# A change to a kernel

A Trainium2 kernel in raw Bass. Each change is traced through the code before it is run; then its result is given, and at the end why.

## The inputs

From the reference program:

~~~python
kernel_name = 'mk_seq_preln_d4_jaxref_r8_30f0a4'
~~~

The reference program's inputs, by name, type and shape:

~~~text
L0_attn_x: float32 [16, 256, 128]
L0_attn_gamma: float32 [128]
L0_attn_w_q: float32 [128, 1024]
L0_attn_w_kv: float32 [128, 2048]
L0_attn_null_kv: float32 [16, 4, 64]
L0_attn_q_scale: float32 [64]
L0_attn_k_scale: float32 [64]
L0_attn_w_out: float32 [1024, 128]
L0_ffn_w1: float32 [128, 512]
L0_ffn_b1: float32 [512]
L0_ffn_w2: float32 [512, 128]
L0_ffn_b2: float32 [128]
L1_attn_Wc_down: float32 [128, 64]
L1_attn_Wq_up: float32 [64, 128]
L1_attn_Wkv_up: float32 [64, 16]
L1_attn_Wc_proj: float32 [128, 128]
L1_ffn_w1_w: float32 [512, 128]
L1_ffn_w1_s: float32 [512]
L1_ffn_w2_w: float32 [512, 128]
L1_ffn_w2_s: float32 [512]
L1_ffn_h1_w: float32 [512, 512]
L1_ffn_h1_s: float32 [512]
L1_ffn_h2_w: float32 [512, 512]
L1_ffn_h2_s: float32 [512]
L1_ffn_w3_w: float32 [128, 512]
L1_ffn_w3_s: float32 [128]
L2_attn_W_qkv: float32 [128, 3072]
L2_attn_b_qkv: float32 [3072]
L2_attn_W_out: float32 [1024, 128]
L2_attn_b_out: float32 [128]
L2_ffn_gate_w: float32 [8, 128]
L2_ffn_gate_b: float32 [8]
L2_ffn_w1: float32 [8, 512, 128]
L2_ffn_b1: float32 [8, 512]
L2_ffn_w2: float32 [8, 128, 512]
L2_ffn_b2: float32 [8, 128]
L3_attn_w_in: float32 [384, 128]
L3_attn_b_in: float32 [384]
L3_attn_w_out: float32 [128, 128]
L3_attn_b_out: float32 [128]
L3_ffn_W_r: float32 [128, 128]
L3_ffn_W_k: float32 [128, 128]
L3_ffn_W_v: float32 [128, 128]
L3_ffn_mu_r: float32 [128]
L3_ffn_mu_k: float32 [128]
~~~

## The kernel

This version passes the check below. Parts that the changes do not touch are left out, as marked.

~~~python
from contextlib import ExitStack
import numpy as np
import concourse.bass as bass
from concourse import mybir
ALU = mybir.AluOpType
ACT = mybir.ActivationFunctionType
F32 = mybir.dt.float32
F32R = mybir.dt.float32r
BF16 = mybir.dt.bfloat16
X = mybir.AxisListType.X
NSEQ = 16
NT = 2 * NSEQ
# ... lines 13 to 23 left out
class Port:
    def __init__(self, eng, own):
        self.e, self.seen, self.own, self.n = eng, {}, own, 0
    def wait_ge(self, sem, n):
        if n > self.seen.get(id(sem), 0):
            self.seen[id(sem)] = n
            self.e.wait_ge(sem, n)
    def step(self, ins):
        ins.then_inc(self.own, 1)
        self.n += 1
        return self.n
# ... lines 35 to 56 stand in the diff
    def full_of(self, *name):
        return self.full[self.table[name][0]]
    def out_of(self, *name):
        return self.out[self.table[name][0]]
# ... lines 61 to 80 left out
class Wide:
    def __init__(self, K, s, kind, loads=()):
        self.K, self.s, self.kind = K, s, kind
        self.causal = kind == 0
        if kind == 0:
            first, last, unit = 8, 9, 24
            self.tk = {"qk": 0, "turn": 6, "mx": 9, "v": 12, "mT": 15, "st": 17, "pv": 19, "OT": 22, "out": 23}
        else:
            first, last, unit = 6, 5, 16
            self.tk = {"turn": 0, "v": 2, "mx": 4, "mT": 6, "st": 8, "pv": 10, "OT": 13, "out": 15}
        self.apart = (self.tk["st"] - self.tk["mx"]) // 4
# ... lines 92 to 98 left out
        sb = K.scratch
        self.zT = [sb(f"zT{s}_{i}", [128, 512], F32R) for i in range(3)]
# ... lines 101 to 104 left out
        self.OT = [sb(f"OT{s}_{i}", [128, 2, 256], F32) for i in range(2)]
# ... lines 106 to 108 left out
        self.P = [sb(f"P{s}_{i}", [128, self.w], F32) for i in range(6)]
        self.O = [sb(f"O{s}_{i}", [128, 2, 256], F32) for i in range(3)]
        self.rs = [sb(f"rs{s}_{i}", [128, 2, 2], F32) for i in range(2)]
        self.hi_in, self.ones, self.op, self.z_hi, self.kb_in = (
            K.sem(f"{n}{s}") for n in ("hi_in", "ones", "op", "z_hi", "kb_in"))
        if kind == 0:
# ... lines 115 to 123 left out
            self.sqs, self.unitq, self.nul, self.pnull, self.rec, self.m_sm, self.nvs_in, self.snl = (
                K.sem(f"{n}{s}") for n in ("sqs", "unitq", "nul", "pnull", "rec", "m_sm", "nvs_in", "snl"))
        else:
# ... lines 127 to 129 left out
            self.bo_in, self.one_in = (K.sem(f"{n}{s}") for n in ("bo_in", "one_in"))
        K.end_scratch()
    G, AC = (0, 1, 2, 3, 4, 5, 6), (7,)
    def y(self, b):
        return "y", self.s, b
# ... lines 135 to 140 left out
    def part(self, name, k):
        n = k - self.tk.get(name, 99)
        return n if 0 <= n < {"qk": 2, "turn": 2, "mx": 2, "st": 2, "pv": 2}.get(name, 1) else None
# ... lines 144 to 154 left out
        K = self.K
        ps = K.ps.take(pe, self.G, "beff")
# ... lines 157 to 162 left out
        K, z = self.K, self.zT[b % 3]
# ... lines 164 to 168 left out
        K, s, z = self.K, self.s, self.z[(2 * b + 1 if self.kind == 0 else b) % len(self.z)]
# ... lines 170 to 185 left out
    def pe_unit(self, pe, b, u, k):
        K, s, g, kind = self.K, self.s, 4 * b + u, self.kind
        zT, QH, QL, KH, KL = self.zT[b % 3], self.QH[g % 4], self.QL[g % 4], self.KH[g % 4], self.KL[g % 4]
# ... lines 189 to 218 left out
        if self.part("mT", k) is not None:
            ps = K.ps.take(pe, self.G, "mT", s, g)
            nm = K.nm[g % 2]
            if kind == 0:
                pe.wait_ge(self.m_sm, g + 1)
            else:
                for h in range(4):
                    pe.wait_ge(*K.ps.read("mx", s, g, h))
# ... lines 227 to 239 left out
        if self.part("OT", k) is not None:
            ps = K.ps.take(pe, self.G, "OT", s, g)
            O = self.O[g % 3]
            for pr in range(2):
                pe.wait_ge(*K.ps.read("pv", s, g, pr))
                for i in range(2):
                    p = K.tr(ps[:, 256 * pr + 128 * i:256 * pr + 128 * i + 128], O[:, i, 128 * pr:128 * pr + 128])
            p.then_inc(K.ps.full_of("OT", s, g), 1)
        if self.part("out", k) is not None:
            y = K.ps.take(pe, self.AC, *self.y(b)) if u == 0 else K.ps.ap(*self.y(b))
            pe.wait_ge(*K.ps.read("OT", s, g))
# ... lines 251 to 261 left out
    def pe_scores(self, pe, n, g_st, g_mx):
        K, s = self.K, self.s
        st = mx = ()
        if g_st is not None:
            st = [K.ps.take(pe, self.G, "st", s, g_st, 2 * n + par) for par in range(2)]
        if g_mx is not None:
            mx = [K.ps.take(pe, self.G, "mx", s, g_mx, 2 * n + par) for par in range(2)]
# ... lines 269 to 283 left out
        K, w = self.K, 128 if n else 256
        pe.wait_ge(K.masks_in, 2)
        for ps in st:
            o = ps[:, :].rearrange("p (a c) -> p a c", c=256)[:, :, 0:128]
            K.acc(o, K.identb[:, :], K.mk[:, 2, :].unsqueeze(1).to_broadcast([128, 2, 128]), start=True)
        for ps in mx:
            o = ps[:, 0:2 * w].rearrange("p (a c) -> p a c", a=2)[:, :, w - 128:w]
            K.acc(o, K.identb[:, :], K.mk[:, 0, :].unsqueeze(1).to_broadcast([128, 2, 128]), start=True)
    def pe_mx0(self, ps, g, n):
        K, KB, QH, KH, u, w = self.K, self.KB, self.QH[g % 4], self.KH[g % 4], g % 4, 128 if n else 256
# ... lines 294 to 297 left out
        for pr in range(2):
            for par in range(2):
                r = slice(64 * par, 64 * par + 64)
                p = K.acc(ps[par][:, w * pr:w * pr + w], self.on[r, :], KB[r, 2 * u + pr, 0:w])
                if pr == 1:
                    p.then_inc(K.ps.full_of("mx", self.s, g, 2 * n + par), 1)
    def pe_mx2(self, ps, g, pr):
        K, QH, KH = self.K, self.QH[g % 4], self.KH[g % 4]
        for qt in range(2):
            for par in range(2):
# ... lines 308 to 310 left out
                if qt == 1:
                    p.then_inc(K.ps.full_of("mx", self.s, g, 2 * pr + par), 1)
    def pe_st(self, ps, g, pr):
        K, kind, u, MT = self.K, self.kind, g % 4, self.MT[g % 2]
# ... lines 315 to 327 left out
    def pe_pv(self, pe, g, u, pr):
        K, s, kind, V = self.K, self.s, self.kind, self.V[g % 4]
        pv = K.ps.take(pe, self.G, "pv", s, g, pr)
# ... lines 331 to 367 left out
        K, kind, e = self.K, self.kind, ac.e
# ... lines 369 to 379 left out
        K, s, e = self.K, self.s, ac.e
# ... lines 381 to 396 left out
    def act_unit(self, ac, b, u, k):
        K, s, g, e, kind = self.K, self.s, 4 * b + u, ac.e, self.kind
# ... lines 399 to 410 left out
        if n is not None:
# ... lines 412 to 415 left out
            if kind == 0:
                ac.wait_ge(K.qs8_in, 1)
                i = e.activation(hi[:, :, :].rearrange("p a c -> p (a c)"), ps[:, :], ACT.Identity, bias=0.0,
                                 scale=K.pc("ks") if n else K.qs8[:, 0:1])
            else:
                for pr in range(2):
                    i = e.activation(hi[:, pr, :], ps[:, 256 * pr:256 * pr + 256], ACT.Identity,
                                     bias=K.pc("a2_bk" if n else "a2_bq", 2 * u + pr))
# ... lines 424 to 437 left out
        if self.part("mT", k) is not None:
            ps = K.ps.ap("mT", s, g)
            if g >= 2:
                ac.wait_ge(*K.ps.filled("pv" if kind == 0 else "st", s, g - 2, 1 if kind == 0 else 3))
# ... lines 442 to 447 left out
        if n is not None:
            for h in (2 * n, 2 * n + 1):
                at = 4 * g + h
                if at >= 6:
                    ac.wait_ge(*K.ps.filled("pv", s, (at - 6) // 4, (at - 6) % 4 // 2))
                ac.wait_ge(*K.ps.filled("st", s, g, h))
                e.activation(self.P[at % 6][:, :], K.ps.ap("st", s, g, h)[:, 0:self.w], ACT.Exp, bias=0.0,
                             scale=1.0 if kind == 0 else 0.125).then_inc(K.ps.out_of("st", s, g, h), 1)
        if self.part("OT", k) is not None:
            if g >= 2:
                ac.wait_ge(*self.out_done(g - 2))
            ac.wait_ge(*K.ps.filled("OT", s, g))
            e.activation(self.OT[g % 2][:, :, :].rearrange("p a c -> p (a c)"), K.ps.ap("OT", s, g)[:, :],
                         ACT.Copy).then_inc(K.ps.out_of("OT", s, g), 1)
    def dve(self, dv):
        K, e = self.K, dv.e
# ... lines 464 to 479 left out
        K, s, e = self.K, self.s, dv.e
# ... lines 481 to 509 left out
    def dve_unit(self, dv, b, u, k):
        K, s, g, e, kind = self.K, self.s, 4 * b + u, dv.e, self.kind
        n = self.part("qk", k - 1)
        if n is not None:
            at = 2 * g + n
            dv.wait_ge(*K.ps.read("qk", s, g, n))
            e.tensor_reduce(self.ss[g % 4][:, 8 * n:8 * n + 8], self.sqr[at % 3][:, :].rearrange("p (a c) -> p a c", c=64),
                            X, ALU.add).then_inc(self.sqs, 1)
# ... lines 518 to 535 left out
        if n is not None:
            if kind == 0:
                self.dve_mx0(dv, g, n)
            else:
                nm = K.nm[g % 2]
# ... lines 541 to 543 left out
                for par in range(2):
                    ps = K.ps.ap("mx", s, g, 2 * n + par)
                    dv.wait_ge(*K.ps.filled("mx", s, g, 2 * n + par))
                    e.tensor_reduce(nm[:, :, 64 * par + n], ps[:, :].rearrange("p (t c) -> p t c", t=2), X, ALU.max,
                                    negate=True).then_inc(K.ps.out_of("mx", s, g, 2 * n + par), 1)
# ... lines 549 to 555 left out
    def dve_mx0(self, dv, g, n):
        K, s, e, sm = self.K, self.s, dv.e, self.sm[g % 4]
        w, o = (128, 0) if n else (256, 4)
        for par in range(2):
            ps = K.ps.ap("mx", s, g, 2 * n + par)
            dv.wait_ge(*K.ps.filled("mx", s, g, 2 * n + par))
            e.tensor_reduce(sm[:, o + 2 * par:o + 2 * par + 2], ps[:, 0:2 * w].rearrange("p (a c) -> p a c", a=2), X,
                            ALU.max, negate=True).then_inc(K.ps.out_of("mx", s, g, 2 * n + par), 1)
        if n == 0:
            return
        nm = K.nm[g % 2]
        for j in range(4):
            dv.wait_ge(*K.ps.read("mx", s, g, j))
# ... lines 569 to 583 left out
        K, e, v = self.K, dv.e, self.nvs
# ... lines 585 to 594 left out
    def dve_pv(self, dv, g, pair):
        K, s, e = self.K, self.s, dv.e
        rs, O = self.rs[pair], self.O[g % 3]
        if g >= 3:
            dv.wait_ge(*K.ps.filled("OT", s, g - 3))
        dv.wait_ge(*K.ps.filled("pv", s, g, pair))
        v = K.ps.ap("pv", s, g, pair)[:, 0:260].rearrange("p (a c) -> p a c", c=65)
        n = dv.step(e.reciprocal(rs[:, :, :].rearrange("p t h -> p (t h)"), v[:, :, 64]))
        dv.after(n)
        e.tensor_tensor(O[:, :, 128 * pair:128 * pair + 128].rearrange("p t (h c) -> p t h c", c=64),
                        v[:, :, 0:64].rearrange("p (t h) c -> p t h c", t=2),
                        rs[:, :, :].unsqueeze(3).to_broadcast([128, 2, 2, 64]), ALU.mult).then_inc(
            K.ps.out_of("pv", s, g, pair), 1)
    def dve_null(self, dv, b, u):
        K, s, g, e, ss, sm = self.K, self.s, 4 * b + u, dv.e, self.ss[(4 * b + u) % 4], self.sm[(4 * b + u) % 4]
# ... lines 610 to 624 left out
        e.tensor_reduce(sm[:, 8:16], sm[:, 16:32].rearrange("p (a n) -> p a n", n=2), X, ALU.max, negate=True).then_inc(
            self.snl, 1)
    def pool(self, po):
        K, s, e = self.K, self.s, po.e
# ... lines 629 to 647 left out
    def pool_unit(self, po, g, k):
        K, s, e, ss = self.K, self.s, po.e, self.ss[g % 4]
# ... lines 650 to 659 left out
        if k == self.tk["mx"] + 3:
# ... lines 661 to 671 left out
        K, s = self.K, self.s
# ... lines 673 to 686 left out
class Narrow:
    def __init__(self, K, s, kind, loads=()):
        self.K, self.s, self.kind = K, s, kind
        if kind == 1:
            self.tk = {"zT": 5, "lt": 8, "raw": 11, "kz": 14}
            first = 14
        else:
            self.tk = {"zT": 5, "raw": 8, "v": 9}
            first = 11
        items = []
        for b in range(NSEQ):
            items.append((8 * b, 0, "prep", (b,), max(self.tk.values()) + 1))
            for u in range(4):
                items.append((8 * b + first + 2 * u, 1, "unit", (b, u), 19))
            items.append((8 * b + first + 6 + 21, 2, "final", (b,), 4))
        self.order = ticks(items + [(at, 3, "load", (ld,), ld.parts) for at, ld in loads])
        sb = K.scratch
        self.zT = [sb(f"zT{s}_{i}", [128, 512], F32R) for i in range(2)]
        self.z = [sb(f"z{s}_{i}", [128, 2, 128], F32) for i in range(2)]
        self.qa = [sb(f"qa{s}_{i}", [128, 2, 16, 32], F32R) for i in range(3)]
        self.ka = [sb(f"ka{s}_{i}", [128, 2, 4 if kind == 1 else 16, 32], F32R) for i in range(3)]
# ... lines 708 to 714 stand in the diff
        self.rs = [sb(f"rs{s}_{i}", [128, 8], F32) for i in range(2)]
        self.V = [sb(f"V{s}_{i}", [128, 2, 32 if kind == 1 else 168], F32) for i in range(4)]
        self.z_hi, self.clear, self.hi_in, self.qk8 = (K.sem(f"{n}{s}") for n in ("z_hi", "clear", "hi_in", "qk8"))
        self.v_in, self.masked = K.sem(f"v_in{s}"), K.sem(f"masked{s}")
        if kind == 1:
            self.lt = [sb(f"lt{s}_{i}", [128, 512], F32R) for i in range(2)]
            self.l_hi = K.sem(f"l_hi{s}")
        else:
            self.row = sb(f"row{s}", [1, 640], F32)
# ... lines 724 to 730 stand in the diff
        return b if self.kind == 1 else 4 * b + u
    def pe(self, pe):
        if self.kind == 3:
# ... lines 734 to 742 left out
        K = self.K
        ps = K.ps.take(pe, self.G, "beff3")
        pe.wait_ge(K.wn_in, 16)
        pe.wait_ge(K.par_in, 16)
        pe.e.matmul(ps[0:1, 0:128], K.pc("a3_bv"), K.wN[:, 1, :], start=True, stop=True).then_inc(
            K.ps.full_of("beff3"), 1)
    def pe_prep(self, pe, b, k):
        K, s, kind, zT, tk = self.K, self.s, self.kind, self.zT[b % 2], self.tk
        if k == tk["zT"]:
            ps = K.ps.take(pe, self.G, "zT", s, b)
            pe.wait_ge(K.zs, K.nb[s] + 2 * b + 2)
            for i in range(2):
                p = K.tr(ps[:, 128 * i:128 * i + 128], self.z[b % 2][:, i, :])
            p.then_inc(K.ps.full_of("zT", s, b), 1)
        if kind == 1 and k == tk["lt"]:
            ps = K.ps.take(pe, self.G, "lt", s, b)
            pe.wait_ge(*K.ps.read("zT", s, b))
            K.weights(pe, "s")
            K.mm3(ps[:, 0:256], K.W(K.wS, 1024, 128), (zT[:, 0:256], zT[:, 256:512])).then_inc(
                K.ps.full_of("lt", s, b), 1)
        if kind == 1 and k == tk["raw"]:
            ps = K.ps.take(pe, self.G, "raw", s, b)
            pe.wait_ge(*K.ps.read("lt", s, b))
            lt = self.lt[b % 2]
            for i in range(2):
                p = K.mm3(ps[:, 144 * i:144 * i + 144],
                          (lt[:, 128 * i:128 * i + 128], lt[:, 256 + 128 * i:384 + 128 * i]), K.W(K.wS, 1152, 144))
            p.then_inc(K.ps.full_of("raw", s, b), 1)
        if kind == 1 and k == tk["kz"]:
            self.pe_turn(pe, b, self.ka[b % 3][:, :, :, :], "kz", s, b)
        if kind == 3 and k == tk["raw"]:
# ... lines 774 to 778 left out
            for i in range(2):
                K.acc(ps[:, 256 * i:256 * i + 256], self.row[:, 512:640], self.row[:, 0:256], start=i == 0)
            for i in range(2):
                hi, lo, w = zT[:, 128 * i:128 * i + 128], zT[:, 256 + 128 * i:384 + 128 * i], K.W(K.wS, 0, 256)
                K.acc(ps[:, 256 * i:256 * i + 256], hi, w[0])
                K.acc(ps[:, 256 * i:256 * i + 256], lo, w[0])
                p = K.acc(ps[:, 256 * i:256 * i + 256], hi, w[1])
            p.then_inc(K.ps.full_of("raw", s, b), 1)
        if kind == 3 and k == tk["v"]:
            ps = K.ps.take(pe, self.G, "v", s, b)
            for i in range(2):
                p = K.mm3(ps[:, 128 * i:128 * i + 128],
                          (zT[:, 128 * i:128 * i + 128], zT[:, 256 + 128 * i:384 + 128 * i]), K.W(K.wS, 256, 128))
            p.then_inc(K.ps.full_of("v", s, b), 1)
    def pe_turn(self, pe, b, parts, *name):
        K = self.K
        ps = K.ps.take(pe, self.G, *name)
        pe.wait_ge(*K.ps.read("raw", self.s, b))
        pe.wait_ge(self.qk8, b + 1)
        for i in range(2):
            p = K.tr(ps[:, 128 * i:128 * i + 128], fv(parts[:, i, :, :].rearrange("p h c -> p (h c)")))
        p.then_inc(K.ps.full_of(*name), 1)
    def pe_unit(self, pe, b, u, k):
        K, s, kind, g = self.K, self.s, self.kind, 4 * b + u
        at = self.kz_of(b, u)
        kz, qa, qT, q2 = self.kz[at % len(self.kz)], self.qa[b % 3], self.qT[g % 4], self.q2[g % 4]
        if k == 0:
            if kind == 3:
                self.pe_turn(pe, b, self.ka[b % 3][:, :, 4 * u:4 * u + 4, :], "kz", s, g)
            self.pe_turn(pe, b, qa[:, :, 4 * u:4 * u + 4, :], "qT", s, g)
# ... lines 809 to 816 stand in the diff
        if k == 15:
            V = self.V[b % 4]
            pv = K.ps.take(pe, self.G, "pv", s, g)
            pe.wait_ge(*((self.v_in, b + 1) if kind == 1 else K.ps.read("v", s, b)))
# ... lines 821 to 828 stand in the diff
        if k == 18:
            ps = K.ps.take(pe, self.G, "pT", s, g)
            pe.wait_ge(*K.ps.read("pv", s, g))
            for i in range(2):
                p = K.tr(ps[:, 128 * i:128 * i + 128], self.Ts[g % 3][:, 128 * i:128 * i + 128])
            p.then_inc(K.ps.full_of("pT", s, g), 1)
    def partner(self, b, u, k):
        g = 4 * b + u + k - 7
        return (g // 4, g % 4, 11 - k) if g < 4 * NSEQ else None
    def pe_scores(self, pe, mx, st):
        K, s, kind, todo = self.K, self.s, self.kind, []
        if mx is not None:
# ... lines 841 to 858 stand in the diff
            pe.wait_ge(*K.ps.read("qT", s, g))
        for m in range(2):
            if st is not None:
# ... lines 862 to 877 stand in the diff
            ps = K.ps.take(pe, self.G, "OT", s, b)
            for u in range(4):
                pe.wait_ge(*K.ps.read("pT", s, 4 * b + u))
            for i in range(2):
                p = K.tr(ps[:, 128 * i:128 * i + 128], self.O[b % 3][:, i, :])
            p.then_inc(K.ps.full_of("OT", s, b), 1)
        if k == 3:
            ps = K.ps.take(pe, self.G, *self.y(b))
            pe.wait_ge(*K.ps.read("OT", s, b))
            pe.wait_ge(K.wn_in, 16)
            if self.kind == 3:
                pe.wait_ge(*K.ps.read("beff3"))
                for i in range(2):
                    K.acc(ps[:, 128 * i:128 * i + 128], self.row[:, 512:640], self.row[:, 384:512], start=i == 0)
            for i in range(2):
                p = K.acc(ps[:, 128 * i:128 * i + 128], self.OT[b % 2][:, 128 * i:128 * i + 128],
                          K.wN[:, 0 if self.kind == 1 else 1, :], start=self.kind == 1 and i == 0)
            p.then_inc(K.ps.full_of(*self.y(b)), 1)
    def act(self, ac):
        self.K.stage_free(ac, self.s)
        ac.wait_ge(self.clear, len(self.V) + len(self.qa) + len(self.ka))
# ... lines 899 to 908 left out
        ps = self.K.ps.ap("raw", self.s, b)
# ... lines 910 to 915 left out
    def act_prep(self, ac, b, k):
        K, s, kind, e, tk = self.K, self.s, self.kind, ac.e, self.tk
        if k == tk["zT"]:
            if b >= 2:
                ac.wait_ge(*(K.ps.filled("lt", s, b - 2) if kind == 1 else K.ps.filled("v", s, b - 2)))
            ac.wait_ge(*K.ps.filled("zT", s, b))
            e.activation(self.zT[b % 2][:, 0:256], K.ps.ap("zT", s, b)[:, 0:256], ACT.Copy).then_inc(self.z_hi, 1)
        if kind == 1 and k == tk["lt"]:
            if b >= 2:
                ac.wait_ge(*K.ps.filled("raw", s, b - 2))
            ac.wait_ge(*K.ps.filled("lt", s, b))
            e.activation(self.lt[b % 2][:, 0:256], K.ps.ap("lt", s, b)[:, 0:256], ACT.Copy).then_inc(self.l_hi, 1)
        if k == tk["raw"]:
            if b >= 3:
                ac.wait_ge(*K.ps.filled("q2", s, 4 * (b - 3) + 3))
            ac.wait_ge(*K.ps.filled("raw", s, b))
            rq, rk = self.raw(b)
            for t in range(2):
                e.activation(self.qa[b % 3][:, t, :, 0:8], rq[:, t], ACT.Copy)
# ... lines 935 to 937 left out
            if kind == 1:
                if b >= 4:
                    ac.wait_ge(*K.ps.filled("pv", s, 4 * (b - 4) + 3))
                e.activation(self.V[b % 4][:, :, 0:8],
                             K.ps.ap("raw", s, b)[:, 0:288].rearrange("p (t c) -> p t c", t=2)[:, :, 136:144],
# ... lines 943 to 949 stand in the diff
                ac.wait_ge(*K.ps.filled("pv", s, 4 * (b - 4) + 3))
            ac.wait_ge(*K.ps.filled("v", s, b))
            for t in range(2):
# ... lines 953 to 957 left out
        ac.e.activation(o[:, :], self.K.ps.ap(*name)[:, 0:256], ACT.Copy).then_inc(self.K.ps.out_of(*name), 1)
    def act_unit(self, ac, b, u, k):
        K, s, g, e = self.K, self.s, 4 * b + u, ac.e
# ... lines 961 to 982 stand in the diff
            self.act_turn(ac, self.Ts[g % 3], "pv", s, g)
    def act_final(self, ac, b, k):
        if k == 0:
            if b >= 2:
                ac.wait_ge(*self.K.ps.filled(*self.y(b - 2)))
            self.act_turn(ac, self.OT[b % 2], "OT", self.s, b)
    def dve(self, dv):
        K, e = self.K, dv.e
        K.stage_free(dv, self.s)
        dv.wait_ge(self.clear, len(self.V) + len(self.qa) + len(self.ka))
# ... lines 993 to 1006 left out
    def dve_prep(self, dv, b, k):
        K, s, kind, e, tk = self.K, self.s, self.kind, dv.e, self.tk
# ... lines 1009 to 1021 left out
            e.tensor_tensor(zT[:, 256:512], K.ps.ap("zT", s, b)[:, 0:256], fv(zT[:, 0:256]), ALU.subtract).then_inc(
                K.ps.out_of("zT", s, b), 1)
        if kind == 1 and k == tk["lt"]:
            dv.wait_ge(self.l_hi, b + 1)
            lt = self.lt[b % 2]
            e.tensor_tensor(lt[:, 256:512], K.ps.ap("lt", s, b)[:, 0:256], fv(lt[:, 0:256]), ALU.subtract).then_inc(
                K.ps.out_of("lt", s, b), 1)
        if k == tk["raw"]:
            rq, rk = self.raw(b)
            qa, ka = self.qa[b % 3], self.ka[b % 3]
# ... lines 1032 to 1036 left out
            for t in range(2):
                i = e.tensor_tensor(qa[:, t, :, 8:16], rq[:, t], fv(qa[:, t, :, 0:8]), ALU.subtract)
            i.then_inc(K.ps.out_of("raw", s, b), 1)
# ... lines 1040 to 1050 stand in the diff
            dv.wait_ge(*K.ps.filled("pT", s, g))
            n = dv.step(e.reciprocal(rs[:, :], v[:, :, 8]))
            dv.after(n)
            if b >= 3 and u == 0:
                dv.wait_ge(*K.ps.filled("OT", s, b - 3))
            e.tensor_tensor(self.O[b % 3][:, :, 32 * u:32 * u + 32].rearrange("p t (h c) -> p t h c", c=8),
                            v[:, :, 0:8].rearrange("p (t h) c -> p t h c", t=2),
                            rs[:, :].rearrange("p (t h) -> p t h", t=2).unsqueeze(3).to_broadcast([128, 2, 4, 8]),
                            ALU.mult).then_inc(K.ps.out_of("pT", s, g), 1)
    def dve_final(self, dv, b, k):
        K, e = self.K, dv.e
# ... lines 1062 to 1065 left out
    def pool(self, po):
        K, s, kind, e = self.K, self.s, self.kind, po.e
# ... lines 1068 to 1073 left out
        for q in self.qa:
# ... lines 1075 to 1081 left out
        for name, a, k in self.order:
            if name == "prep":
# ... lines 1084 to 1087 left out
                if k == self.tk["raw"]:
                    qa, ka = self.qa[b % 3], self.ka[b % 3]
                    po.wait_ge(self.clear, len(self.V) + len(self.qa) + len(self.ka))
                    po.wait_ge(self.hi_in, b + 1)
                    e.tensor_copy(ka[:, :, :, 8:16], ka[:, :, :, 0:8])
                    e.tensor_copy(qa[:, :, :, 16:24], qa[:, :, :, 0:8])
                    e.memset(fv(qa[:, :, :, 24:25].rearrange("p t h c -> p (t h) c")), 0.0).then_inc(self.qk8, 1)
            elif name == "unit" and k in (10, 11):
                self.pool_mask(po, 4 * a[0] + a[1], k - 10)
            elif name == "load":
# ... lines 1098 to 1110 stand in the diff
            sp.e.dma_start(self.row[:, 0:384], self.K.t["row3"]).then_inc(self.row_in, 16)
        for name, a, k in self.order:
            if name == "load":
                a[0].sp(sp, k)
class Ffn:
    G = (0, 1, 2, 3, 4, 5, 6, 7)
    def base(self, K, s, items, loads):
        self.K, self.s = K, s
        self.order = ticks(items + [(at, 3, "load", (ld,), ld.parts) for at, ld in loads])
        sb = K.scratch
        self.zT = [sb(f"zT{s}_{i}", [128, 2, 512], F32R) for i in range(3)]
        self.z = [sb(f"z{s}_{i}", [128, 4, 128], F32) for i in range(3)]
        self.yb = [sb(f"yb{s}_{i}", [128, 512], F32) for i in range(3)]
        self.z_hi, self.y_in = K.sem(f"z_hi{s}"), K.sem(f"y_in{s}")
    def y(self, g):
        return "y", self.s, g
# ... lines 1127 to 1173 left out
        K, s = self.K, self.s
# ... lines 1175 to 1186 left out
        K, s = self.K, self.s
        ps = K.ps.take(pe, self.G, "zT", s, g)
# ... lines 1189 to 1193 left out
        K, s = self.K, self.s
# ... lines 1195 to 1199 left out
        K, s, zT = self.K, self.s, self.zT[g % 3]
        dv.wait_ge(self.z_hi, g + 1)
        dv.e.tensor_tensor(zT[:, 1, :], K.ps.ap("zT", s, g)[:, :], fv(zT[:, 0, :]), ALU.subtract).then_inc(
            K.ps.out_of("zT", s, g), 1)
    def pe_out(self, pe, g, yb):
        K = self.K
        ps = K.ps.take(pe, self.G, *self.y(g))
# ... lines 1207 to 1210 left out
        K = self.K
# ... lines 1212 to 1214 left out
    def hidden_buffers(self, K, s, nhr):
        self.hf = [K.scratch(f"hf{s}_{i}", [128, 512], F32) for i in range(6)]
        self.hr = [K.scratch(f"hr{s}_{i}", [128, 2, 2, 512], F32R) for i in range(nhr)]
        self.h_hi, self.h_lo_v, self.h_lo_p = (K.sem(f"{n}{s}") for n in ("h_hi", "h_lo_v", "h_lo_p"))
# ... lines 1219 to 1251 left out
        K = self.K
# ... lines 1253 to 1257 left out
class Ffn0(Ffn):
    def __init__(self, K, s, loads=()):
        self.base(K, s, [(2 * g, 0, "group", (g,), 10) for g in range(8)], loads)
        self.hidden_buffers(K, s, 5)
        K.end_scratch()
        self.places(lambda name, a, k: (a[0], k - 4) if name == "group" and 4 <= k <= 7 else None)
    def pe_group(self, pe, g, k):
        K, s, z = self.K, self.s, self.zT[g % 3]
# ... lines 1266 to 1279 left out
    def act_group(self, ac, g, k):
        K, s, e = self.K, self.s, ac.e
        if k == 2:
            self.act_zT(ac, g, "h", s, g - 3, 3)
        if 3 <= k <= 6:
# ... lines 1285 to 1287 left out
            e.activation(self.h_slot(g, j)[:, :], K.ps.ap("h", s, g, j)[:, :], ACT.Gelu, bias=K.pc("f_b1", j),
                         scale=1.0).then_inc(K.ps.out_of("h", s, g, j), 1)
        if k == 8:
# ... lines 1291 to 1293 left out
            e.activation(self.yb[g % 3][:, :], K.ps.ap("out", s, g)[:, :], ACT.Identity, bias=K.pc("f_b2")).then_inc(
# ... lines 1295 to 1299 left out
        K, s = self.K, self.s
# ... lines 1301 to 1312 left out
class Ffn1(Ffn):
    def __init__(self, K, s, loads=()):
        self.base(K, s, [(12 * g, 0, "group", (g,), 20) for g in range(8)], loads)
        self.hidden_buffers(K, s, 5)
        self.gate = K.sem(f"gate{s}")
        K.end_scratch()
        def key(name, a, k):
            if name != "group":
                return None
            for n, first in enumerate((4, 9, 14)):
                if first <= k <= first + 3:
                    return 3 * a[0] + n, k - first
            return None
        self.places(key)
        self.gated = places(self.order, lambda name, a, k: (a[0], k - 4) if name == "group" and 4 <= k <= 7 else None)
    def pe_group(self, pe, g, k):
        K, s, z = self.K, self.s, self.zT[g % 3]
# ... lines 1330 to 1352 left out
    def act_group(self, ac, g, k):
        K, s, e = self.K, self.s, ac.e
        if k == 2:
            self.act_zT(ac, g, "h1", s, g - 3, 3, 1)
        if 3 <= k <= 6:
# ... lines 1358 to 1360 left out
            e.activation(self.h_slot(3 * g, j)[:, :], K.ps.ap("h1", s, g, j, 0)[:, :], ACT.Silu, bias=0.0,
                         scale=K.pc("t_s1", j)).then_inc(K.ps.out_of("h1", s, g, j, 0), 1)
        for n, first in enumerate((8, 13)):
            if first <= k <= first + 3:
# ... lines 1365 to 1367 left out
                e.activation(self.h_slot(3 * g + n + 1, j)[:, :], K.ps.ap("h", s, g, n, j)[:, :], ACT.Gelu, bias=0.0,
                             scale=K.pc("t_h2" if n else "t_h1", j)).then_inc(K.ps.out_of("h", s, g, n, j), 1)
        if k == 18:
# ... lines 1371 to 1373 left out
            e.activation(self.yb[g % 3][:, :], K.ps.ap("out", s, g)[:, :], ACT.Identity, bias=0.0,
                         scale=K.pc("t_s3")).then_inc(K.ps.out_of("out", s, g), 1)
# ... lines 1376 to 1387 left out
        K, s, e = self.K, self.s, dv.e
# ... lines 1389 to 1410 left out
class Ffn2(Ffn):
    def __init__(self, K, s, loads=()):
        items = [(24 * g, 0, "group", (g,), 6) for g in range(8)]
        items += [(24 * g + 3 * x + 5, 1, "expert", (g, x), 7 if x == 7 else 6) for g in range(8) for x in range(8)]
        self.base(K, s, items, loads)
        self.hidden_buffers(K, s, 5)
        self.acc = [K.scratch(f"ac{s}_{i}", [128, 512], F32) for i in range(2)]
        self.gs = [K.scratch(f"g{s}_{i}", [128, 3, 32], F32) for i in range(2)]
        self.e_sum, self.e_mul, self.e_first, self.g_out = (K.sem(f"{n}{s}") for n in ("e_sum", "e_mul", "e_1", "g_out"))
        K.end_scratch()
        self.gT = [K.eb[:, 8 + 4 * i:12 + 4 * i, :].rearrange("p a c -> p (a c)") for i in range(2)]
        self.selb = K.eb[:, 0:8, :]
        self.places(lambda name, a, k: (8 * a[0] + a[1], k - 1) if name == "expert" and 1 <= k <= 4 else None)
# ... lines 1424 to 1426 left out
        K, s, z = self.K, self.s, self.zT[g % 3]
# ... lines 1428 to 1444 left out
        K, s, z = self.K, self.s, self.zT[g % 3]
# ... lines 1446 to 1467 left out
    def act_expert(self, ac, g, x, k):
        K, s, e = self.K, self.s, ac.e
# ... lines 1470 to 1476 left out
        if 0 <= k <= 3:
            self.act_h_free(ac, a, k)
            ac.wait_ge(*K.ps.filled("h", s, a, k))
            e.activation(self.h_slot(a, k)[:, :], K.ps.ap("h", s, a, k)[:, :], ACT.Relu, bias=K.pc("m_b1", 4 * x + k),
                         scale=1.0).then_inc(K.ps.out_of("h", s, a, k), 1)
# ... lines 1482 to 1489 left out
    def dve_group(self, dv, g, k):
        K, s, e = self.K, self.s, dv.e
# ... lines 1492 to 1495 left out
        G = self.gs[g % 2]
        if k == 3:
# ... lines 1498 to 1516 left out
            e.tensor_tensor(l4, c4, mcv.unsqueeze(2).to_broadcast([128, 4, 8]), ALU.is_ge).then_inc(self.g_out, 1)
# ... lines 1518 to 1524 left out
        K, s, e = self.K, self.s, dv.e
# ... lines 1526 to 1542 left out
    def pool_expert(self, po, g, x, k):
        K, s, e = self.K, self.s, po.e
# ... lines 1545 to 1547 left out
        if k == 5 and x > 0:
            acc = self.acc[g % 2]
# ... lines 1550 to 1553 left out
            e.tensor_tensor(acc[:, :], acc[:, :], self.yb[a % 3][:, :], ALU.add).then_inc(self.e_sum, 1)
class Ffn3(Ffn):
    def __init__(self, K, s, loads=()):
        self.base(K, s, [(g, 0, "group", (g,), 9) for g in range(8)], loads)
        sb = K.scratch
        self.hr = [sb(f"hr{s}_{i}", [128, 4, 512], F32R) for i in range(3)]
        self.f = [sb(f"f{s}_{i}", [128, 512], F32) for i in range(4)]
        self.rg = [sb(f"rg{s}_{i}", [128, 512], F32) for i in range(4)]
        self.kf = [sb(f"kf{s}_{i}", [128, 512], F32) for i in range(3)]
        self.zin = [sb(f"zi{s}_{i}", [128, 2, 257], F32) for i in range(4)]
        self.zb = [sb(f"zb{s}_{i}", [128, 2, 256], F32) for i in range(4)]
        self.k_T = [sb(f"kT{s}_{i}", [128, 2, 512], F32R) for i in range(2)]
        K.end_scratch()
        self.zero, self.prev, self.mix, self.split, self.k_split = (
            K.sem(f"{n}{s}") for n in ("zero", "prev", "mix", "split", "k_split"))
        self.mixes = places(self.order, lambda name, a, k: (a[0], k - 3) if name == "group" and k in (3, 4) else None)
    def pe_group(self, pe, g, k):
        K, s = self.K, self.s
# ... lines 1572 to 1592 left out
        K, s, e = self.K, self.s, ac.e
# ... lines 1594 to 1610 left out
        K, s, e = self.K, self.s, dv.e
# ... lines 1612 to 1649 left out
        K, s, e = self.K, self.s, po.e
# ... lines 1651 to 1665 left out
        K = self.K
# ... lines 1667 to 1669 left out
class Load:
    def __init__(self, K, name, dst, o, src, dve=False, slow=False):
        self.K, self.name, self.dst, self.o, self.src = K, name, dst, o, src
        n = -(-src.shape[1] // 512)
        self.by_dve = [dve and c % 2 == 1 for c in range(n)]
        self.part = [[c] for c in range(n)] if slow else [list(range(c, min(c + 2, n))) for c in range(0, n, 2)]
        self.parts = len(self.part)
        self.no = [None] * n
    def number(self, k):
        K = self.K
# ... lines 1680 to 1701 left out
        K, n, (a, b) = self.K, self.no[c], self.cols(c)
# ... lines 1703 to 1714 left out
class Whole:
    def __init__(self, K, src):
        self.K, self.src, self.parts = K, src, 1
# ... lines 1718 to 1728 left out
class Core:
    def __init__(self, nc, ctx, t, out):
        self.nc, self.ctx, self.t, self.out = nc, ctx, t, out
        self.stage = ExitStack()
        def sb(name, shape, dt=F32):
            return ctx.enter_context(nc.sbuf_tensor(name, shape, dt))
        sem = self.sem
# ... lines 1736 to 1743 left out
        self.identb = sb("identb", [128, 128], BF16)
        self.eb = sb("eb", [8, 16, 128], BF16)
        self.mk = sb("mk", [128, 6, 128], BF16)
        self.nhalf = sb("nhalf", [128, 32])
        self.stat = [sb(f"stat{i}", [128, 10]) for i in range(8)]
        self.qs8 = sb("qs8", [128, 1])
# ... lines 1750 to 1757 stand in the diff
        self.om_in, self.selb_in, self.stored, self.pn_in = (sem(n) for n in ("om_in", "selb_in", "stored", "pn_in"))
        self.mv, self.rstd, self.zs = (sem(n) for n in ("mv", "rstd", "zs"))
        self.x_in = [sem(f"x_in{i}") for i in range(4)]
        self.a0_in = [sem(f"a0_in{i}") for i in range(6)]
        self.wo_in, self.wn_in = sem("wo_in"), sem("wn_in")
        self.a0_hi, self.a0_lo_v, self.a0_lo_p = (sem(n) for n in ("a0_hi", "a0_lo_v", "a0_lo_p"))
        self.c_in = {n: sem(f"{n}_in") for n in ("mkd", "nk", "blk", "wqT")}
        self.nk_sq, self.nk_max, self.nk_pow, self.nk_zero, self.nk_unit = (
            sem(n) for n in ("nk_sq", "nk_max", "nk_pow", "nk_zero", "nk_unit"))
        self.stg_in = [sem(f"stg_in{i}") for i in range(2)]
        self.w_hi, self.w_lo_v, self.w_lo_p = (sem(n) for n in ("w_hi", "w_lo_v", "w_lo_p"))
# ... lines 1769 to 1791 left out
        for st in self.stages:
# ... lines 1793 to 1804 left out
    def chunks(self, sem, n):
        at = len(self.freed)
        for c in range(n):
            self.freed.append((sem, c + 1))
            self.hi_of.append(0)
        return at
    def sem(self, name):
        return self.ctx.enter_context(self.nc.semaphore(name))
    def scratch(self, name, shape, dt):
        return self.stage.enter_context(self.nc.sbuf_tensor(name, shape, dt))
# ... lines 1815 to 1821 left out
    def weights(self, port, name):
        for sem, n in self.loaded[name]:
            port.wait_ge(sem, n)
# ... lines 1825 to 1842 left out
    def acc(self, o, l, r, start=False):
        return self.te.matmul(o, l, r, start=start, stop=True, skip_group_check=True)
# ... lines 1845 to 1868 left out
    def pre_sp(self, sp):
# ... lines 1870 to 1877 left out
        e.dma_start(FW[:, 640:1408], t["mk"]).then_inc(c_in["mkd"], 16)
# ... lines 1879 to 1894 left out
    def pre_dve(self, dv):
# ... lines 1896 to 1900 left out
        e.tensor_copy(self.identb[:, :], self.ident[:, :]).then_inc(self.masks_in, 1)
        dv.wait_ge(c_in["mkd"], 16)
        e.tensor_copy(self.mk[:, :, :].rearrange("p a b -> p (a b)"), FW[:, 640:1408]).then_inc(self.masks_in, 1)
# ... lines 1904 to 1931 left out
        ps = self.ps.take(pe, (0,), "nk2")
# ... lines 1933 to 1935 left out
        ps = self.ps.take(pe, (1,), "nq")
# ... lines 1937 to 1942 left out
    def pre_pool(self, po):
# ... lines 1944 to 1946 left out
        for nm in self.nm:
            po.e.memset(fv(nm[:, :, :].rearrange("p a b -> p (a b)")), 1.0).then_inc(self.nm_in, 1)
# ... lines 1949 to 1966 left out
        K = Core(nc, ctx, t, out)
# ... lines 1968 to 2004 left out
def lay_out(i):
# ... lines 2006 to 2014 left out
    pv = {
# ... lines 2016 to 2037 left out
    mk = np.zeros((128, 6, 128))
# ... lines 2039 to 2110 left out
~~~

## The check

Each version is built for the chip and then run in the instruction-level simulator with its race detector on. The run must end, and the outputs must be finite and agree with the reference within bounds. A version can fail by a data race, a semaphore race, a deadlock, NaN or inf, wrong values, a read of memory that it has not written, or a refusal by the build. The simulator fills memory that was never written with NaN and refuses most reads of bytes that still belong to an earlier tile. The race detector takes semaphore waits and drains, with what follows from them, as order. Queue order serves between TensorE's matmuls and transposes, except in the row-tile case below; on another engine it does not order a compute instruction's write after an earlier compute instruction's read, whatever the distance. It also counts as data races, when nothing orders them, two engines on one PSUM bank and 32-partition quadrant, reads included; two matmuls from different row tiles of one tiling mode into one bank and quadrant; and two Pool instructions in which different Q7 cores both read or both write the same 16 partitions, the cores being counted from each operand's start partition. A wait on an engine's compute instruction covers its earlier compute instructions. Most reads of SBUF or PSUM bytes last written under another tensor's name are refused, padding included.

## Change 1, to the kernel above

~~~diff
--- before.py
+++ after.py
@@ -35,22 +35,27 @@
     def after(self, n):
         self.wait_ge(self.own, n)
 class Psum:
-    def __init__(self, banks, full, out):
-        self.banks, self.full, self.out = banks, full, out
-        self.n, self.turn, self.table = [0] * 8, {}, {}
+    def __init__(self, two, sem):
+        self.views = [two[i // 2][:, 512 * (i % 2):512 * (i % 2) + 512] for i in range(8)]
+        self.views += [t[:, :].rearrange("p (a c) -> p a c", a=2) for t in two]
+        self.lies = [{i} for i in range(8)] + [{2 * i, 2 * i + 1} for i in range(4)]
+        self.full, self.out = ([sem(f"{n}{i}") for i in range(12)] for n in ("full", "out"))
+        self.n, self.turn, self.table = [0] * 12, {}, {}
     def take(self, pe, ring, *name):
         k = self.turn.get(ring, 0)
         self.turn[ring] = k + 1
         b = ring[k % len(ring)]
-        pe.wait_ge(self.out[b], self.n[b])
+        for other in range(12):
+            if self.n[other] and self.lies[b] & self.lies[other]:
+                pe.wait_ge(self.out[other], self.n[other])
         self.n[b] += 1
         self.table[name] = (b, self.n[b])
-        return self.banks[b]
+        return self.views[b]
     def ap(self, *name):
-        return self.banks[self.table[name][0]]
+        return self.views[self.table[name][0]]
     def filled(self, *name):
         b, n = self.table[name]
-        return self.full[b], n
+        return self.full[b], 2 * n if b >= 8 else n
     def read(self, *name):
         b, n = self.table[name]
         return self.out[b], n
@@ -708,7 +713,7 @@
         self.kz = [sb(f"kz{s}_{i}", [128, 256], F32R) for i in range(4 if kind == 1 else 8)]
         self.qT = [sb(f"qT{s}_{i}", [128, 256], F32R) for i in range(4)]
         self.q2 = [sb(f"q2{s}_{i}", [128, 256], F32R) for i in range(4)]
-        self.P = [sb(f"P{s}_{i}", [128, 384], F32) for i in range(12)]
+        self.P = [sb(f"P{s}_{i}", [128, 2, 512], F32) for i in range(6)]
         self.Ts = [sb(f"Ts{s}_{i}", [128, 256], F32) for i in range(3)]
         self.O = [sb(f"O{s}_{i}", [128, 2, 128], F32) for i in range(3)]
         self.OT = [sb(f"OT{s}_{i}", [128, 256], F32) for i in range(2)]
@@ -724,7 +729,7 @@
             self.row_in, self.one_in = K.sem(f"row_in{s}"), K.sem(f"one_in{s}")
         K.end_scratch()
         self.scale = 8 ** -0.5
-    G = (0, 1, 2, 3, 4, 5, 6, 7)
+    SC, G = (8, 9), (4, 5, 6, 7)
     def y(self, b):
         return "y", self.s, b
     def kz_of(self, b, u):
@@ -809,8 +814,8 @@
         if k in (3, 4) and g < 7 - k:
             self.pe_scores(pe, (b, u, k - 3), None)
         if k == 7:
-            for h in range(4):
-                pe.wait_ge(*K.ps.read("mx", s, g, h))
+            for n in range(2):
+                pe.wait_ge(*K.ps.read("mx", s, g, n))
             self.pe_turn(pe, b, qa[:, :, 4 * u:4 * u + 4, :], "q2", s, g)
         if k in (10, 11):
             self.pe_scores(pe, self.partner(b, u, k), (b, u, k - 10))
@@ -821,8 +826,8 @@
             for kt in range(2):
                 for h in range(4):
                     if kt == 0:
-                        pe.wait_ge(self.masked, 4 * g + h + 1)
-                    P, o = self.P[(4 * g + h) % 12], 0 if kind == 1 else 9 * (4 * u + h)
+                        pe.wait_ge(self.masked, 2 * g + h // 2 + 1)
+                    P, o = self.P[(2 * g + h // 2) % 6][:, h % 2, :], 0 if kind == 1 else 9 * (4 * u + h)
                     p = K.acc(pv[32 * h:32 * h + 32, 128 * kt:256], V[:, kt, o:o + 32],
                               P[:, 256:384] if kt else P[:, 0:256], start=kt == 0)
             p.then_inc(K.ps.full_of("pv", s, g), 1)
@@ -841,18 +846,18 @@
             b, u, n = mx
             g, at = 4 * b + u, self.kz_of(b, u)
             kz, qT = self.kz[at % len(self.kz)], self.qT[g % 4]
-            ps = [K.ps.take(pe, self.G, "mx", s, g, 2 * n + i) for i in range(2)]
+            ps = K.ps.take(pe, self.SC, "mx", s, g, n)
             pe.wait_ge(K.masks_in, 2)
             for i in range(2):
                 if kind == 1:
-                    K.acc(ps[i][:, 128:384], K.identb[:, :], K.mk[:, 4:6, :], start=True)
+                    K.acc(ps[:, i, 128:384], K.identb[:, :], K.mk[:, 4:6, :], start=True)
                 else:
-                    K.acc(ps[i][:, 0:384], K.identb[:, :], K.mk[:, 3:6, :], start=True)
+                    K.acc(ps[:, i, 0:384], K.identb[:, :], K.mk[:, 3:6, :], start=True)
         if st is not None:
             b2, u2, n2 = st
             g2, at2 = 4 * b2 + u2, self.kz_of(b2, u2)
             kz2, q2 = self.kz[at2 % len(self.kz)], self.q2[g2 % 4]
-            ps2 = [K.ps.take(pe, self.G, "st", s, g2, 2 * n2 + i) for i in range(2)]
+            ps2 = K.ps.take(pe, self.SC, "st", s, g2, n2)
             pe.wait_ge(*K.ps.read("q2", s, g2))
         if mx is not None:
             pe.wait_ge(*K.ps.read("kz", s, at))
@@ -862,16 +867,16 @@
                 for i in range(2):
                     r = slice(64 * n2 + 32 * i, 64 * n2 + 32 * i + 32)
                     c, q = ((0, 0), (256, 128))[m]
-                    p = K.acc(ps2[i][:, c:c + 256 - q], kz2[r, 128 * m:128 * m + 128], q2[r, q:256], start=m == 0)
+                    p = K.acc(ps2[:, i, c:c + 256 - q], kz2[r, 128 * m:128 * m + 128], q2[r, q:256], start=m == 0)
                     if m == 1:
-                        p.then_inc(K.ps.full_of("st", s, g2, 2 * n2 + i), 1)
+                        p.then_inc(K.ps.full_of("st", s, g2, n2), 1)
             if mx is not None:
                 for i in range(2):
                     r = slice(64 * n + 32 * i, 64 * n + 32 * i + 32)
                     q, c = ((slice(128, 256), slice(0, 256)), (slice(0, 128), slice(256, 384)))[m]
-                    p = K.acc(ps[i][:, c], qT[r, q], kz[r, 0:c.stop - c.start])
+                    p = K.acc(ps[:, i, c], qT[r, q], kz[r, 0:c.stop - c.start])
                     if m == 1:
-                        p.then_inc(K.ps.full_of("mx", s, g, 2 * n + i), 1)
+                        p.then_inc(K.ps.full_of("mx", s, g, n), 1)
     def pe_final(self, pe, b, k):
         K, s = self.K, self.s
         if k == 0:
@@ -943,7 +948,7 @@
                              ACT.Copy).then_inc(self.v_in, 1)
         if kind == 1 and k == tk["kz"]:
             if b >= 4:
-                ac.wait_ge(*K.ps.filled("st", s, 4 * (b - 4) + 3, 3))
+                ac.wait_ge(*K.ps.filled("st", s, 4 * (b - 4) + 3, 1))
             self.act_turn(ac, self.kz[b % 4], "kz", s, b)
         if kind == 3 and k == tk["v"]:
             if b >= 4:
@@ -961,22 +966,22 @@
         if k == 0:
             if self.kind == 3:
                 if g >= 8:
-                    ac.wait_ge(*K.ps.filled("st", s, g - 8, 3))
+                    ac.wait_ge(*K.ps.filled("st", s, g - 8, 1))
                 self.act_turn(ac, self.kz[g % 8], "kz", s, g)
             if g >= 4:
-                ac.wait_ge(*K.ps.filled("mx", s, g - 4, 3))
+                ac.wait_ge(*K.ps.filled("mx", s, g - 4, 1))
             self.act_turn(ac, self.qT[g % 4], "qT", s, g)
         if k == 7:
             if g >= 4:
-                ac.wait_ge(*K.ps.filled("st", s, g - 4, 3))
+                ac.wait_ge(*K.ps.filled("st", s, g - 4, 1))
             self.act_turn(ac, self.q2[g % 4], "q2", s, g)
         if k in (10, 11):
-            for h in (2 * k - 20, 2 * k - 19):
-                if g >= 3:
-                    ac.wait_ge(*K.ps.filled("pv", s, g - 3))
-                ac.wait_ge(*K.ps.filled("st", s, g, h))
-                e.activation(self.P[(4 * g + h) % 12][:, :], K.ps.ap("st", s, g, h)[:, 0:384], ACT.Exp, bias=0.0,
-                             scale=self.scale).then_inc(K.ps.out_of("st", s, g, h), 1)
+            n = k - 10
+            if g >= 3:
+                ac.wait_ge(*K.ps.filled("pv", s, g - 3))
+            ac.wait_ge(*K.ps.filled("st", s, g, n))
+            e.activation(self.P[(2 * g + n) % 6][:, :, 0:384], K.ps.ap("st", s, g, n)[:, :, 0:384], ACT.Exp, bias=0.0,
+                         scale=self.scale).then_inc(K.ps.out_of("st", s, g, n), 1)
         if k == 15:
             if g >= 3:
                 ac.wait_ge(*K.ps.filled("pT", s, g - 3))
@@ -1040,11 +1045,11 @@
     def dve_unit(self, dv, b, u, k):
         K, s, g, e = self.K, self.s, 4 * b + u, dv.e
         if k in (3, 4):
-            for h in (2 * k - 6, 2 * k - 5):
-                ps, nm = K.ps.ap("mx", s, g, h), self.qa[b % 3][:, :, 4 * u + h, 24:25]
-                dv.wait_ge(*K.ps.filled("mx", s, g, h))
-                e.tensor_reduce(nm[:, 1], ps[:, 0:256], X, ALU.max, negate=True)
-                e.tensor_reduce(nm[:, 0], ps[:, 256:384], X, ALU.max, negate=True).then_inc(K.ps.out_of("mx", s, g, h), 1)
+            n = k - 3
+            ps, nm = K.ps.ap("mx", s, g, n), self.qa[b % 3][:, :, 4 * u + 2 * n:4 * u + 2 * n + 2, 24]
+            dv.wait_ge(*K.ps.filled("mx", s, g, n))
+            e.tensor_reduce(nm[:, 1], ps[:, :, 0:256], X, ALU.max, negate=True)
+            e.tensor_reduce(nm[:, 0], ps[:, :, 256:384], X, ALU.max, negate=True).then_inc(K.ps.out_of("mx", s, g, n), 1)
         if k == 18:
             v = K.ps.ap("pT", s, g)[:, 0:256].rearrange("p (a c) -> p a c", c=32)
             rs = self.rs[g % 2]
@@ -1098,13 +1103,14 @@
                 a[0].pool(po, k)
     def pool_mask(self, po, g, n):
         K, s, e = self.K, self.s, po.e
-        for h in (2 * n, 2 * n + 1):
-            P = self.P[(4 * g + h) % 12][:, :].rearrange("p (a c) -> p a c", c=128)
-            po.wait_ge(*K.ps.read("st", s, g, h))
-            if self.kind == 3:
-                e.affine_select(P[:, 1, :], P[:, 1, :], [[-1, 128]], ALU.is_ge, 0.0, base=0, channel_multiplier=1)
-            e.affine_select(P[:, 0:3:2, :], P[:, 0:3:2, :], [[0, 2], [1, 128]], ALU.is_ge, 0.0, base=0,
-                            channel_multiplier=-1).then_inc(self.masked, 1)
+        P = self.P[(2 * g + n) % 6]
+        own = P[:, :, :].rearrange("p h (a c) -> p (h a) c", c=256)[:, :, 0:128]
+        po.wait_ge(*K.ps.read("st", s, g, n))
+        if self.kind == 3:
+            e.affine_select(P[:, :, 128:256], P[:, :, 128:256], [[0, 2], [-1, 128]], ALU.is_ge, 0.0, base=0,
+                            channel_multiplier=1)
+        e.affine_select(own, own, [[0, 4], [1, 128]], ALU.is_ge, 0.0, base=0, channel_multiplier=-1).then_inc(
+            self.masked, 1)
     def sp(self, sp):
         if self.kind == 3:
             self.K.stage_free(sp, self.s)
@@ -1750,8 +1756,7 @@
         self.nm = [sb(f"nm{i}", [128, 2, 128], F32R) for i in range(2)]
         self.om_r, self.om_k = sb("om_r", [128, 1]), sb("om_k", [128, 1])
         self.gw = sb("gw", [128, 2, 8], F32R)
-        self.ps = Psum([ctx.enter_context(nc.psum_tensor(f"ps{i}", [128, 512], F32)) for i in range(8)],
-                       [sem(f"full{i}") for i in range(8)], [sem(f"out{i}") for i in range(8)])
+        self.ps = Psum([ctx.enter_context(nc.psum_tensor(f"ps{i}", [128, 1024], F32)) for i in range(4)], sem)
         self.own = {n: sem(f"own_{n}") for n in ("pe", "act", "dve", "pool", "sp")}
         self.par_in, self.ident_in, self.masks_in = (sem(n) for n in ("par_in", "id_in", "masks_in"))
         self.qs8_in, self.nm_in = (sem(n) for n in ("qs8_in", "nm_in"))
~~~

### Trace

1. Hunks, in order.
- `Psum` takes four tensors and has twelve views: 0 to 7 are single banks, 8 to 11 are bank pairs. It has 12 `full` and 12 `out` semaphores. `take` waits on every overlapping view, and `filled` doubles the count for pairs.
- `Narrow.P` goes from 12 × [128,384] to 6 × [128,2,512].
- Rings become `SC=(8,9)`, `G=(4,5,6,7)`.
- `pe_unit` waits on two `mx` names and indexes `P` and `masked` by pair.
- `pe_scores` takes one pair view per `mx` and per `st`.
- ACT uses last-score index 1 instead of 3, and one Exp per pair.
- DVE does two reduces per pair.
- `pool_mask` works per pair.
- `Core` allocates four [128,1024] PSUM tensors.

2. PSUM geometry. Four tensors × 4096 bytes = 16 KiB per partition, the whole PSUM. View 5 is `two[2][:, 512:1024]`, one 2 KiB bank. View 8 is `two[0]` as [128,2,512], with `a` selecting bank 0 or 1, so `lies[8]={0,1}` agrees with the address. A single matmul writes `ps[:, i, c]`, at most 384 fp32 columns inside one bank, which keeps the Trainium skill's one-bank rule for a matmul. Other stages slice APs where they sliced tensors before: `ps[:, :]` and `[:, 0:260].rearrange` remain well formed.

3. Does the take protect both kinds of view? A `Wide` take of bank 0 after `Narrow` finds `lies[0] & lies[8]`, so it waits `out[8] >= n[8]`. A `Narrow` take of 8 waits on `out[0]`, `out[1]` and `out[8]`. The old self-wait is the case `other == b`; with n zero there was nothing to await. Both directions are covered by that loop.

4. Pair counts. At m == 1, `p.then_inc(K.ps.full_of("mx", s, g, n), 1)` fires for i=0 and i=1, so each fill adds two. The n-th fill ends at 2n, and `filled` returns `2 * n if b >= 8`. Could a later fill's increment satisfy an earlier wait? Fill n+1 passes `take` only after `out[b] >= n`, and its reader increments `out` after waiting for 2n. Value 2n therefore needs both row-tile matmuls of that very fill. Readers add one to `out` per fill: DVE on its second reduce, ACT on its Exp. `read` is n, undoubled, which matches.

5. Slot sequence by hand. Lone `mx` at k=3,4: g0 → 8,9; g1 → 8,9; g2 → 8,9; g3 n0 → 8. At unit 0, k=10: partner g=3, n=1 → 9, then `st` (0,0) → 8. At k=11: `mx` (4,0) → 9, `st` (0,1) → 8. In the middle each tick uses one of each. At the tail `partner` returns None and `st` alternates alone. The full increment count over 64 units is modest.

6. Can two pair slots deadlock? Unit g sits at tick 2g+first+k. `mx` of unit g+3, n=1 is filled at unit g, k=10, the same tick as unit g+3, k=4, where DVE reads it. `st` (g,n) is filled and read by ACT at k=10 or 11. The next take of either slot comes in the next tick. ACT's Exp first waits `pv` of g-3, at relative tick 2g-6+15=2g+9, before 2g+10. DVE's k=18 work needs `pT` from that tick. No take depends on a PE instruction of a later tick.

7. Is a four-bank `G` ring enough? Its tenants are `zT`, `lt`, `raw`, `kz`, `qT`, `q2`, `v`, `pv`, `pT`, `OT`, `y`, `beff3`. ACT drains `kz`, `qT`, `q2`, `pv`, `OT` in their own steps, and DVE drains `zT`, `lt`, `raw`, `pT` in theirs. An item emitting two takes, such as `kz` then `qT` at k=0 for kind 3, finishes the first before the second. ACT's buffer waits go backwards: q2 at k=7 needs `st` g-4 at 2g+3; `Ts` at k=15 needs `pT` g-3 at 2g+12. The readers of `y` and `beff3` are left out; their waits cannot be judged beyond that. No cycle appears in printed lines.

8. Row tiles and banks. `st` with i=0 and i=1 use row tiles 64·n2 and 64·n2+32, writing banks `a=0` and `a=1`. `mx` uses the other half of the rows and the other view. Hence four row tiles meet four banks. Next tick another row tile may use bank 0, but only after the reader's `out`, which follows the earlier matmuls. Start flags: each bank's first matmul has start, either the mask matmul or m=0 of `st`. For kind 1 the mask covers 128:384 but clears bits of the whole bank, so columns 0:128 are overwritten, as the Trainium skill's PSUM page states.

9. Reads over two banks. Exp reads [128,2,384] and the reduces read [128,2,256] and [128,2,128], striding 512 fp32. The Trainium skill's PSUM and advanced pages support this: a later step of one 2 KiB row reaches the next bank of the same partition, and several banks may be read by one instruction. PE cannot write either bank before `out`, so no collision follows.

10. Statistic layout. `qa[...][:, :, 4u+2n:4u+2n+2, 24]` is [128,2,2]; `nm[:, 1]` is [128,2], matching a reduce over X of [128,2,256]. Query tile 1 gets columns 0:256 and tile 0 gets 256:384, as the matmul's q and c order writes. `q2` waits for both pairs before the transpose. The earlier PE read of `qa` for `qT` precedes the `mx` fill DVE waits on.

11. `P` slots. ACT writes `(2g+n)%6`, PE reads `(2g+h//2)%6`, row `h%2`: g=0 uses 0,1; g=3 returns to 0,1 after `pv` of g=0; g=63 uses 126%6=0 and 1. `masked` after pair n of g is 2g+n+1, and PE waits `2g + h//2 + 1`. Is the padding 384:512 ever read? Exp writes 0:384; PE reads 0:256 and 256:384. Pool's `own` has (h a) step 256, giving bases 0, 256, 512, 768, each 128 wide: columns 0:128 and 256:384 of each half. Padding is untouched.

12. Pool. The kind 3 mask touches 128:256, disjoint from `own`; every operand starts at partition 0, so each core keeps its 16 partitions. Pattern sizes [2,128] and [4,128] match the shapes, and zero steps repeat the same triangle. `read("st", s, g, n)` orders Pool after Exp.

13. Space. `P` grows from 18,432 to 24,576 bytes. Kind 3 scratch sums to about 87,872 bytes, below `Ffn3`'s 96,288 from printed lines, so if `end_scratch` (left out) restarts the region the peak is unchanged. Eight more semaphores are added; the full total is not printed. `stage_free` is left out too.

14. Weighing. No fault was met. The riskiest new access is the Exp over two banks while PE runs ahead; it closes on `return self.full[b], 2 * n if b >= 8 else n` together with the overlap loop in `take`. Remaining doubt lies in left-out readers and space. The forecast is a pass.

Verdict before the run: it passes the check (chance of passing: 86 in 100).

### Result

The version passed the check. It also gave the right result on a Trainium2 chip.

## Why change 1 passed

A near version failed with a data race:

~~~text
PsumBankConflict: PSUM bank conflict (core 0): Activation READ(ps3) and the earlier PE WRITE(ps3) both use PSUM bank 7, partitions 0-31, and nothing orders them: the earlier instruction is PE instruction #7448 and engine Activation is only synchronized with PE instructions through #7446.
Prior Instruction I-9110 :  PE Matmult out=[dt.float32@ps3_set+896:[[1024, 128], [1, 128]]] in=[dt.float32@ident_set:[[128, 128], [1, 128]], dt.float32@ka2_0_set+128:[[256, 128], [1, 128]]] start_tensor_calc=True stop_tensor_calc=True is_transpose=True tile_size=(128, 128) tile_position=(0, 0)  update:S[full15]++1
[cut]
~~~

From that version to this one (the hunks that bear on the fault; 8 others are left out):

~~~diff
--- before.py
+++ after.py
@@ -39,16 +39,13 @@
         self.views = [two[i // 2][:, 512 * (i % 2):512 * (i % 2) + 512] for i in range(8)]
         self.views += [t[:, :].rearrange("p (a c) -> p a c", a=2) for t in two]
-        self.views += [two[3][:, 256 * i:256 * i + 256] for i in range(4)]
-        self.lies = [{i} for i in range(8)] + [{2 * i, 2 * i + 1} for i in range(4)] + [{6 + i // 2} for i in range(4)]
-        self.full, self.out = ([sem(f"{n}{i}") for i in range(16)] for n in ("full", "out"))
-        self.n, self.turn, self.table = [0] * 16, {}, {}
-    def apart(self, a, b):
-        return not self.lies[a] & self.lies[b] or (a != b and a >= 12 and b >= 12)
+        self.lies = [{i} for i in range(8)] + [{2 * i, 2 * i + 1} for i in range(4)]
+        self.full, self.out = ([sem(f"{n}{i}") for i in range(12)] for n in ("full", "out"))
+        self.n, self.turn, self.table = [0] * 12, {}, {}
     def take(self, pe, ring, *name):
         k = self.turn.get(ring, 0)
         self.turn[ring] = k + 1
         b = ring[k % len(ring)]
-        for other in range(16):
-            if self.n[other] and not self.apart(b, other):
+        for other in range(12):
+            if self.n[other] and self.lies[b] & self.lies[other]:
                 pe.wait_ge(self.out[other], self.n[other])
         self.n[b] += 1
@@ -733,5 +730,5 @@
         K.end_scratch()
         self.scale = 8 ** -0.5
-    SC, H, G = (8, 9, 10), (12, 13, 14, 15), (6, 7)
+    SC, G = (8, 9), (4, 5, 6, 7)
     def y(self, b):
         return "y", self.s, b
@@ -801,5 +798,5 @@
     def pe_turn(self, pe, b, parts, *name):
         K = self.K
-        ps = K.ps.take(pe, self.H, *name)
+        ps = K.ps.take(pe, self.G, *name)
         pe.wait_ge(*K.ps.read("raw", self.s, b))
         pe.wait_ge(self.qk8, b + 1)
~~~

PSUM reuse is where this could most easily have broken, because one bank now lies under both a single-bank view and a pair view. In `take`, the test `self.lies[b] & self.lies[other]` awaits `out` of every view sharing a physical bank with the one taken. `2 * n if b >= 8` makes a pair's reader wait for both row-tile matmuls.

The near version cut bank 7 into views 14 and 15, and its `apart` let two different half views pass without a wait. The message shows a PE transpose at `ps3_set+896` updating `full15`. That is column 384 of bank 7, the second half of view 15, and its source `ka2_0` marks it as a `pe_turn` of `kz`. Activation was reading ps3 in bank 7, ordered only through #7446, while this write is #7448. The read was likely of view 14, since a reader of view 15 would have waited on `full15`; the read's columns are cut off.

The rule comes from the stated check and the Trainium skill's PSUM page: two engines may not share a bank and quadrant, disjoint columns included. With `G = (4, 5, 6, 7)` each such tile owns a whole bank, so no second tile can be written beside a live reader.

The trace in hindsight. The forecast was right. Step 3 decided it, with step 4 closing the doubled count; step 9 then rests on both for the two-bank Exp. No step's conclusion here is false, but step 9 misplaces a source: that a later step of one 2 KiB row reaches the next bank of the same partition is measured on the SBUF page, and the advanced page supports only the read of several banks by one instruction. Recounted against the code: P 18,432 to 24,576 bytes, kind 3 scratch 87,872, `Ffn3` 96,288, eight added semaphores, and the slot order of step 5 all agree. Step 7 left the readers of `y` and `beff3` open, and step 13 left `end_scratch`, `stage_free` and the full space total open. The pass settles that no deadlock, race or refusal arises there in the simulated run. The chip run gave the right result as well.

To carry over. When a PSUM allocator gains views of different sizes, check that its reuse wait is keyed on shared physical banks and not on disjoint columns, and that a fill with several increments is awaited at its full count.
